# Start-up loads of a two-layer GNN kernel rearranged over the two hardware DMA queues, with a separate index buffer for the first two edge turns

A Trainium2 kernel in raw Bass, reviewed for correctness before it was run.

## The reference

~~~python
import numpy as np
import jax
import jax.numpy as jnp
def _softmax(x, axis=-1):
    return jax.nn.softmax(x, axis=axis)
def _gelu(x):
    return jax.nn.gelu(x, approximate=True)
def _silu(x):
    return jax.nn.silu(x)
def _sigmoid(x):
    return jax.nn.sigmoid(x)
def _layernorm(x, axis=-1, eps=1e-05):
    m = jnp.mean(x, axis=axis, keepdims=True)
    v = jnp.var(x, axis=axis, keepdims=True)
    return (x - m) / jnp.sqrt(v + eps)
def _scatter_add(tgt, idx, src, axis=0):
    return tgt.at[idx].add(src)
def _segment_sum(src, seg, n):
    return jax.ops.segment_sum(src, seg, n)
kernel_name = 'mk_gnn_preln_d2_gnn_r8_997d68'
def setup_inputs(seed: int=0):
    np.random.seed(seed)
    _w = jnp.asarray
    def _rec_inputs():
        import jax
        import jax.numpy as jnp
        _gk = jax.random.key(seed)
        x = -0.000202 + 1 * jax.random.normal(jax.random.fold_in(_gk, 1), (6250, 128), jnp.float32)
        src = jax.random.randint(jax.random.fold_in(_gk, 2), (100000,), 0, 6250, jnp.int32)
        dst = jnp.minimum((6250 * jax.random.uniform(jax.random.fold_in(_gk, 3), (100000,)) ** 2.0).astype(jnp.int32), 49999)
        _o = jnp.argsort(dst, stable=True)
        src = src[_o]
        dst = dst[_o]
        edge_attr_128 = 7.68618e-05 + 1.00005 * jax.random.normal(jax.random.fold_in(_gk, 11), (100000, 128), jnp.float32)
        return (x, src, dst, edge_attr_128)
    x, src, dst, edge_attr_128 = _rec_inputs()
    def _L0_gnn_setup():
        import jax, jax.numpy as jnp
        import numpy as np
        N_NODES = 6250
        BN_EPS = 1e-05
        def _gine_layer(x, src, dst, edge_attr, W1l, b1l, gl, bl, W2l, b2l):
            msg = jax.nn.relu(x[src] + edge_attr)
            agg = jax.ops.segment_sum(msg, dst, num_segments=N_NODES)
            h = (x + agg) @ W1l + b1l
            mu = jnp.mean(h, axis=0)
            var = jnp.mean(jnp.square(h - mu), axis=0)
            h = (h - mu) * jax.lax.rsqrt(var + BN_EPS) * gl + bl
            h = jax.nn.relu(h)
            h = jax.nn.relu(h @ W2l + b2l)
            return jax.nn.relu(h)
        key = jax.random.key(seed)
        ks = jax.random.split(key, 10)
        n, e, d, L = (N_NODES, 62500, 128, 2)
        x = jax.random.normal(ks[0], (n, d), dtype=jnp.float32)
        edge_index = jax.random.randint(ks[1], (2, e), 0, n, dtype=jnp.int64)
        edge_attr = jax.random.normal(ks[2], (e, d), dtype=jnp.float32)
        W1 = jax.random.normal(ks[3], (L, d, d), dtype=jnp.float32) * 0.05
        b1 = jax.random.normal(ks[4], (L, d), dtype=jnp.float32) * 0.02
        gamma = 1.0 + 0.1 * jax.random.normal(ks[5], (L, d), dtype=jnp.float32)
        beta = 0.1 * jax.random.normal(ks[6], (L, d), dtype=jnp.float32)
        W2 = jax.random.normal(ks[7], (L, d, d), dtype=jnp.float32) * 0.05
        b2 = jax.random.normal(ks[8], (L, d), dtype=jnp.float32) * 0.02
        return {'x': x, 'edge_index': edge_index, 'edge_attr': edge_attr, 'W1': W1, 'b1': b1, 'gamma': gamma, 'beta': beta, 'W2': W2, 'b2': b2}
    _L0_gnn_all = _L0_gnn_setup()
    _L0_gnn_in = {k: v for k, v in _L0_gnn_all.items() if k in ('W1', 'b1', 'gamma', 'beta', 'W2', 'b2')}
    del _L0_gnn_all
    def _L1_gnn_setup():
        import jax, jax.numpy as jnp
        import numpy as np
        N_NODES = 6250
        N_EDGES = 100000
        D = 128
        def _gin_conv(x, edge_index, wA, bA, wB, bB, eps):
            src, dst = (edge_index[0], edge_index[1])
            agg = jax.ops.segment_sum(x[src], dst, num_segments=x.shape[0])
            h = (1.0 + eps) * x + agg
            h = jax.nn.relu(h @ wA.T + bA) @ wB.T + bB
            return h
        key = jax.random.key(seed)
        ks = jax.random.split(key, 8)
        std = 1.0 / np.sqrt(D)
        inp = {'features': jax.random.normal(ks[0], (N_NODES, D), dtype=jnp.float32), 'edge_index': jax.random.randint(ks[1], (2, N_EDGES), 0, N_NODES, dtype=jnp.int64), 'w1a': jax.random.normal(ks[2], (D, D), dtype=jnp.float32) * std, 'b1a': jnp.zeros((D,), dtype=jnp.float32), 'w1b': jax.random.normal(ks[3], (D, D), dtype=jnp.float32) * std, 'b1b': jnp.zeros((D,), dtype=jnp.float32), 'eps1': jnp.float32(0.0), 'w2a': jax.random.normal(ks[4], (D, D), dtype=jnp.float32) * std, 'b2a': jnp.zeros((D,), dtype=jnp.float32), 'w2b': jax.random.normal(ks[5], (D, D), dtype=jnp.float32) * std, 'b2b': jnp.zeros((D,), dtype=jnp.float32), 'eps2': jnp.float32(0.0)}
        return inp
    _L1_gnn_all = _L1_gnn_setup()
    _L1_gnn_in = {k: v for k, v in _L1_gnn_all.items() if k in ('w1a', 'b1a', 'w1b', 'b1b', 'eps1', 'w2a', 'b2a', 'w2b', 'b2b', 'eps2')}
    del _L1_gnn_all
    return {'x': x, 'src': src, 'dst': dst, 'edge_attr_128': edge_attr_128, 'L0_gnn_W1': _L0_gnn_in['W1'], 'L0_gnn_b1': _L0_gnn_in['b1'], 'L0_gnn_gamma': _L0_gnn_in['gamma'], 'L0_gnn_beta': _L0_gnn_in['beta'], 'L0_gnn_W2': _L0_gnn_in['W2'], 'L0_gnn_b2': _L0_gnn_in['b2'], 'L1_gnn_w1a': _L1_gnn_in['w1a'], 'L1_gnn_b1a': _L1_gnn_in['b1a'], 'L1_gnn_w1b': _L1_gnn_in['w1b'], 'L1_gnn_b1b': _L1_gnn_in['b1b'], 'L1_gnn_eps1': _L1_gnn_in['eps1'], 'L1_gnn_w2a': _L1_gnn_in['w2a'], 'L1_gnn_b2a': _L1_gnn_in['b2a'], 'L1_gnn_w2b': _L1_gnn_in['w2b'], 'L1_gnn_b2b': _L1_gnn_in['b2b'], 'L1_gnn_eps2': _L1_gnn_in['eps2']}
def reference(x, src, dst, edge_attr_128, L0_gnn_W1, L0_gnn_b1, L0_gnn_gamma, L0_gnn_beta, L0_gnn_W2, L0_gnn_b2, L1_gnn_w1a, L1_gnn_b1a, L1_gnn_w1b, L1_gnn_b1b, L1_gnn_eps1, L1_gnn_w2a, L1_gnn_b2a, L1_gnn_w2b, L1_gnn_b2b, L1_gnn_eps2):
    import jax
    import jax.numpy as jnp
    def _L0_gnn_ref(x, edge_index, edge_attr, W1, b1, gamma, beta, W2, b2):
        import jax, jax.numpy as jnp
        import numpy as np
        N_NODES = 6250
        BN_EPS = 1e-05
        def _gine_layer(x, src, dst, edge_attr, W1l, b1l, gl, bl, W2l, b2l):
            msg = jax.nn.relu(x[src] + edge_attr)
            agg = jax.ops.segment_sum(msg, dst, num_segments=N_NODES)
            h = (x + agg) @ W1l + b1l
            mu = jnp.mean(h, axis=0)
            var = jnp.mean(jnp.square(h - mu), axis=0)
            h = (h - mu) * jax.lax.rsqrt(var + BN_EPS) * gl + bl
            h = jax.nn.relu(h)
            h = jax.nn.relu(h @ W2l + b2l)
            return jax.nn.relu(h)
        src, dst = (edge_index[0], edge_index[1])
        L = W1.shape[0]
        for l in range(L):
            x = _gine_layer(x, src, dst, edge_attr, W1[l], b1[l], gamma[l], beta[l], W2[l], b2[l])
        return x
    def _L1_gnn_ref(features, edge_index, w1a, b1a, w1b, b1b, eps1, w2a, b2a, w2b, b2b, eps2):
        import jax, jax.numpy as jnp
        import numpy as np
        N_NODES = 6250
        N_EDGES = 100000
        D = 128
        def _gin_conv(x, edge_index, wA, bA, wB, bB, eps):
            src, dst = (edge_index[0], edge_index[1])
            agg = jax.ops.segment_sum(x[src], dst, num_segments=x.shape[0])
            h = (1.0 + eps) * x + agg
            h = jax.nn.relu(h @ wA.T + bA) @ wB.T + bB
            return h
        x = jax.nn.relu(_gin_conv(features, edge_index, w1a, b1a, w1b, b1b, eps1))
        x = _gin_conv(x, edge_index, w2a, b2a, w2b, b2b, eps2)
        return x
    edge_index = jnp.stack([src, dst])
    h = jnp.maximum(_layernorm(x, axis=-1), 0.0)
    x = x + _L0_gnn_ref(h, edge_index, edge_attr_128, L0_gnn_W1, L0_gnn_b1, L0_gnn_gamma, L0_gnn_beta, L0_gnn_W2, L0_gnn_b2)
    h = jnp.maximum(_layernorm(x, axis=-1), 0.0)
    x = x + _L1_gnn_ref(h, edge_index, L1_gnn_w1a, L1_gnn_b1a, L1_gnn_w1b, L1_gnn_b1b, L1_gnn_eps1, L1_gnn_w2a, L1_gnn_b2a, L1_gnn_w2b, L1_gnn_b2b, L1_gnn_eps2)
    return x
_drawn_inputs = setup_inputs
def setup_inputs(seed=0):
    import zlib
    import numpy as np
    out = dict(_drawn_inputs(seed))
    spreads = {'L1_gnn_b1a': (0.0, 0.8),
     'L1_gnn_b1b': (0.0, 0.447),
     'L1_gnn_b2a': (0.0, 0.8),
     'L1_gnn_b2b': (0.0, 0.8)}
    factors = {'edge_attr_128': 8.0,
     'L0_gnn_b1': 8.0,
     'L0_gnn_gamma': 6.108,
     'L0_gnn_beta': 2.954,
     'L0_gnn_b2': 3.635}
    for name, (base, spread) in spreads.items():
        noise = np.random.default_rng([zlib.crc32(name.encode()), seed]).standard_normal(out[name].shape)
        drawn = base * np.exp(spread * noise) if base else spread * noise
        out[name] = jnp.asarray(drawn.astype(out[name].dtype))
    for name, factor in factors.items():
        out[name] = (out[name] * factor).astype(out[name].dtype)
    return out
~~~

## The kernel before

This version passed the check below.

Parts that the change does not touch are left out, as marked.

~~~python
from contextlib import ExitStack
from itertools import accumulate, groupby
from math import sqrt
import concourse.bass as bass
from concourse import mybir
ALU = mybir.AluOpType
ACT = mybir.ActivationFunctionType
AX_X = mybir.AxisListType.X
F32 = mybir.dt.float32
I32 = mybir.dt.int32
I16 = mybir.dt.int16
F16 = mybir.dt.float16
BF16 = mybir.dt.bfloat16
U8 = mybir.dt.uint8
P = 128
NODES = 6250
EDGES = 100000
D = 128
ROW_BYTES = 4 * D
EPP = 4
SUP = P * EPP
SUPERS = -(-EDGES // SUP)
TAIL_START = EDGES - SUP
OVERLAP = SUPERS * SUP - EDGES
SLOTS = 4
TURNS = SUPERS // SLOTS
HALVES = (range(0, 2), range(2, SLOTS))
WINDOWS = len(HALVES)
PAIRED = SUPERS // 2
WIN = 160
BLOCKS = -(-NODES // P)
PADDED = BLOCKS * P
ACC = PADDED + WIN
GB = 4
GROUPS = -(-BLOCKS // GB)
FIRST = P
SECOND = SUPERS - FIRST
LAST_BLOCK = NODES - (BLOCKS - 1) * P
SKIP = 34
COUNTED = SKIP * SLOTS
CHUNKS = COUNTED * EPP
CW = 38
HALF = P // 2
HALVES_OF = 2 * CHUNKS
CB = BLOCKS * CW
CBANKS = -(-CB // 512)
IOTA = (CB // 2 + 3) // 4 * 4
CELL_PARTS = ((0, IOTA), (IOTA, CB))
# ... lines 49 to 63 left out
UNIT_SIZES = unit_sizes()
UNITS = len(UNIT_SIZES)
UNIT_END = list(accumulate(UNIT_SIZES))
UNIT_OF = [k for k, n in enumerate(UNIT_SIZES) for _ in range(n)]
PIECES = [[(0, P)] if UNIT_OF[2 * c] == UNIT_OF[2 * c + 1] else [(0, HALF), (HALF, P)] for c in range(CHUNKS)]
USED_AFTER = list(accumulate(map(len, PIECES)))
UNIT_USED = [USED_AFTER[(e - 1) // 2] - e % 2 for e in UNIT_END]
UNIT_RUNS = []
# ... lines 72 to 74 left out
KEPT_TURNS = TURNS - SKIP
LEFT_PAIRS = KEPT_TURNS // 2
UPG = 12
KEPT = (LEFT_PAIRS + 1) * UPG
RING = 3
XG = 3
CELL_RING = 6
EDGE_TURNS = 2 * TURNS
RAW_TURNS = 2
ROW_SLOT = 2
ROW_TURNS = (13, 22, 30, 39, TURNS - 1)
ROW_START = 3
BY_SYNC = 11
ACT_GROUPS = ((1, 1), (1, 1))
BY_ACT = sum(map(sum, ACT_GROUPS))
ROW_STEP = BY_SYNC + BY_ACT
ROW_LOAD = 4
RAW_CHUNKS = SLOTS * EPP
LAYER_UNITS = [min((k for k in range(UNITS) if UNIT_END[k] % 2 == 0), key=lambda k: abs(UNIT_END[k] - CHUNKS)) + 1, UNITS]
LAYER_CHUNKS = [0] + [UNIT_END[k - 1] // 2 for k in LAYER_UNITS]
COUNT_TURNS = TURNS - 1 - RAW_TURNS
# ... lines 96 to 100 left out
def slot_chunks(n, u):
    chunks = turn_chunks(n)
    return [c for i, c in enumerate(chunks) if 1 + i * (SLOTS - 1) // len(chunks) == u]
def units_in(chunks):
    return [UNIT_OF[e] for c in chunks for e in (2 * c, 2 * c + 1) if e + 1 in UNIT_END]
def row_work(t):
    first = (t - ROW_START) * ROW_STEP
    return [divmod(i, P) for i in range(first, first + ROW_STEP) if 0 <= i < len(ROW_TURNS) * P]
def row_runs(work, most):
    runs = []
    for k, p in work:
        if runs and runs[-1][0] == k and p % 8 and runs[-1][2] < most:
            runs[-1][2] += 1
        else:
            runs.append([k, p, 1])
    return runs
def row_buffer(layer, k):
    return (layer * len(ROW_TURNS) + k) % 2
def buffer_free(layer, k):
    i = layer * len(ROW_TURNS) + k - 2
    if i >= 0:
        return (i // len(ROW_TURNS) * TURNS + ROW_TURNS[i % len(ROW_TURNS)]) * SLOTS + ROW_SLOT + 1
    return (RAW_TURNS + 2) * SLOTS if k else 0
def by_rows(n, u):
    return u == ROW_SLOT and n % TURNS in ROW_TURNS
def landed(n, u):
    return sum(not by_rows(t, u) for t in range(n % XG, n + 1, XG))
# ... lines 128 to 131 left out
MOST_CHUNKS = max(len(turn_chunks(n)) for n in range(EDGE_TURNS))
MOST_HOTS = max(len(turn_chunks(n)) + len(parted(turn_chunks(n))) for n in range(EDGE_TURNS))
SPLIT = [(0, 13), (13, 25), (25, 37), (37, BLOCKS)]
HALF_B = SPLIT[1][1]
PARTS = 3
LN_EPS = 1e-5
BN_EPS = 1e-5
LAYERS = 4
assert TURNS % 2 == 1 and 2 * SLOTS * EPP * WIN <= CELL_RING * CB
assert SUPERS % SLOTS == 0 and OVERLAP % EPP == 0 and SECOND <= P
assert FIRST <= COUNTED < SUPERS and UNITS == KEPT and KEPT_TURNS % 2 == 1 and SKIP % 2 == 0
assert CB % 2 == 0 and CB - IOTA <= IOTA <= 1024 and MOST_CHUNKS <= CELL_RING and EPP * D == 512
assert CBANKS == 4 and UPG * CW <= 512 and HALF_B * UPG >= CELL_RING * BLOCKS // 2
def group_blocks(g):
    return range(g * GB, min((g + 1) * GB, BLOCKS))
def group_cols(g):
    return g * GB * P, len(group_blocks(g)) * P
def real_cols(g):
    c0, n = group_cols(g)
    return min(n, NODES - c0)
def gnn_kernel(nc, x, src, dst, edge_attr, W1, b1, gamma, beta, W2, b2,
               w1a, b1a, w1b, b1b, eps1, w2a, b2a, w2b, b2b, eps2, out):
    with ExitStack() as ctx:
        ctx.enter_context(nc.allow_non_contiguous_dma(reason="columns of biases"))
        def sb(name, shape, dt=F32):
            return ctx.enter_context(nc.sbuf_tensor(name, shape, dt))
        def sem(name):
            return ctx.enter_context(nc.semaphore(name))
        count_store = nc.dram_tensor("count_store", [KEPT, P, CB], F16, kind="Internal").ap()
        table = nc.dram_tensor("node_table", [PADDED, D], F32, kind="Internal").ap()
# ... lines 162 to 176 left out
        hid = sb("hid", [P, PADDED])
        raw = hid[:, 0:4 * SUP].bitcast(I32).rearrange("p (t e) -> p t e", t=4)
        flt = hid[:, 4 * SUP:8 * SUP].rearrange("p (t e) -> p t e", t=4)
        src_c = hid[:, 8 * SUP:8 * SUP + CHUNKS].bitcast(I32).rearrange("p (s j) -> p s j", j=EPP)
        src_hi = hid[:, 8 * SUP + CHUNKS:8 * SUP + 2 * CHUNKS].bitcast(I32).rearrange("p (s j) -> p s j", j=EPP)
        edge_cell = hid[:, 8 * SUP:8 * SUP + CHUNKS]
        RAW0 = 8 * SUP + 3 * CHUNKS + SUPERS
        raw_stats = hid[:, RAW0:RAW0 + 6 * RAW_CHUNKS].rearrange("p (c k) -> p c k", k=6)
        raw_tmp = hid[:, RAW0 + 6 * RAW_CHUNKS:RAW0 + 9 * RAW_CHUNKS].rearrange("p (k c) -> p k c", k=3)
# ... lines 186 to 189 left out
        win_stat = sb("win_stat", [P, 2, 3])
        src_all = sb("src_all", [P, SUPERS + SLOTS, EPP], I32)
        loc_all = sb("loc_all", [P, SUPERS, EPP])
        base_f = hid[0:1, 8 * SUP + 3 * CHUNKS:8 * SUP + 3 * CHUNKS + SUPERS]
        pair_f = sb("pair_f", [1, PAIRED])
        spare = hid[0:1, 0:4 * SUP]
        unit_f = spare[:, 0:KEPT]
        unit_i = sb("unit_i", [1, KEPT], I32)
        shift_f = spare[:, SUP:SUP + SUPERS]
        last_f = spare[:, SUP + SUPERS:SUP + 2 * SUPERS]
        pair_last_f = spare[:, 0:PAIRED]
        reached_f = spare[:, PAIRED:PAIRED + BLOCKS]
        chunk_f = spare[:, SUP + 2 * SUPERS:SUP + 2 * SUPERS + HALVES_OF]
        cell_shift_f = chunk_f
        plan_f = sb("plan_f", [1, 4])
        plan_i = sb("plan_i", [1, 4], I32)
        use_counts = sb("use_counts", [P, 1])
        fit_max = sb("fit_max", [P, 1])
        cell_all = sb("cell_all", [P, CHUNKS])
        src_lo_all = sb("src_lo_all", [P, CHUNKS])
        rows_x = sb("rows_x", [P, BLOCKS, D])
        rows_h = sb("rows_h", [P, BLOCKS, D])
        acc = sb("acc", [P, ACC])
        hid_rows = hid[:, :].rearrange("p (b d) -> p b d", d=D)
        ln_tmp = sb("ln_tmp", [P, 3, BLOCKS])
        ln_neg_mean = sb("ln_neg_mean", [P, BLOCKS])
        ln_var = sb("ln_var", [P, BLOCKS])
        ln_rstd = sb("ln_rstd", [P, BLOCKS])
        bn_stats = sb("bn_stats", [P, GROUPS, 6])
        bn_mv = sb("bn_mv", [P, 2])
        bn_std = sb("bn_std", [P, 1])
        bn_scale = sb("bn_scale", [P, 1])
        bn_shift = sb("bn_shift", [P, 1])
        bn_tmp = sb("bn_tmp", [P, 1])
        idx = sb("idx", [P, 2, SLOTS, EPP], I32)
        xg = sb("xg", [P, XG, SLOTS, EPP, D])
        first_i = sb("first_i", [1, 2, WINDOWS], I32)
        hot = hid[:, 0:2 * SLOTS * EPP * WIN].rearrange("p (q u j w) -> p q u j w", q=2, u=SLOTS, j=EPP)
        late_hot = rows_h[:, :, :].rearrange("p b d -> p (b d)")[:, 0:2 * SLOTS * EPP * WIN].rearrange(
            "p (q c w) -> p q c w", q=2, w=WIN)
        cell_room = sb("cell_room", [P, max(UPG * HALF_B * CW, CELL_RING * CB)], F16)
        last_hot = cell_room[:, 0:2 * SLOTS * EPP * WIN].bitcast(F32).rearrange("p (u j w) -> p u j w", u=SLOTS, j=EPP)
        cells = cell_room[:, 0:CELL_RING * CB].rearrange("p (r c) -> p r c", c=CB)
        counts = [cell_room[:, 0:UPG * HALF_B * CW].rearrange("p (s c) -> p s c", s=UPG),
                  hid[:, :].bitcast(F16)[:, 0:UPG * (BLOCKS - HALF_B) * CW].rearrange("p (s c) -> p s c", s=UPG)]
        row_slot = sb("row_slot", [P, EPP * D])
        row_slots = [row_slot[:, :], hid[:, PADDED - EPP * D:PADDED]]
        product = row_slot[:, 0:UPG * CW].rearrange("p (s c) -> p s c", s=UPG)
        count_out = sb("count_out", [P, 2, CB], F16)
        xp_room = sb("xp_room", [P, BLOCKS * PARTS * D], BF16)
        xp = xp_room[:, :].rearrange("p (b q d) -> p b q d", q=PARTS, d=D)
        w_rows = xp_room[:, 0:8 * D].bitcast(F32).rearrange("p (k d) -> p k d", d=D)
# ... lines 242 to 247 left out
        psG = ctx.enter_context(nc.psum_tensor("psG", [P, 4, 512], F32))
        psA = ctx.enter_context(nc.psum_tensor("psA", [P, 4, 512], F32))
        iota_bank = psG[:, 2, :].bitcast(I16)
        ea_stage = psG[:, 3, 0:EPP * D]
        params_loaded = sem("params_loaded")
        x_loaded = [sem(f"x_loaded{g}") for g in range(GROUPS)]
        src_loaded = sem("src_loaded")
        dst_loaded = sem("dst_loaded")
        consts_made = sem("consts_made")
        pad_cleared = sem("pad_cleared")
        weights_turned = sem("weights_turned")
        weights_ready = sem("weights_ready")
        src_float = sem("src_float")
        src_cells = sem("src_cells")
        src_turned = sem("src_turned")
        src_ready = sem("src_ready")
        loc_float = sem("loc_float")
        loc_turned = sem("loc_turned")
# ... lines 266 to 300 left out
        resid_ready = sem("resid_ready")
        hi_ready = sem("hi_ready")
        rest_ready = sem("rest_ready")
        mid_ready = sem("mid_ready")
        parts_ready = sem("parts_ready")
        firsts_ready = [sem(f"firsts_ready{q}") for q in range(2)]
        slots_opened = sem("slots_opened")
        bn_step = sem("bn_step")
        out_written = sem("out_written")
        raw_var_ready = sem("raw_var_ready")
        raw_std_ready = sem("raw_std_ready")
        raw_centred = sem("raw_centred")
        raw_step = sem("raw_step")
        gathered = [[sem(f"gathered{q}_{u}") for u in range(SLOTS)] for q in range(XG)]
        rows_listed = sem("rows_listed")
        rows_scaled = sem("rows_scaled")
        row_landed = [sem(f"row_landed{k}") for k in range(len(ROW_TURNS))]
        ea_staged = sem("ea_staged")
        ea_loaded = [sem(f"ea_loaded{t}") for t in range(RING)]
        summed = sem("summed")
        msg_ready = sem("msg_ready")
        firsts_set = [sem(f"firsts_set{q}") for q in range(2)]
        hot_set = [sem(f"hot_set{q}") for q in range(2)]
        scattered = [sem(f"scattered{q}") for q in range(2)]
        window_added = sem("window_added")
        windows_opened = sem("windows_opened")
        windows_cleared = sem("windows_cleared")
        edges_added = sem("edges_added")
        src_hot_ready = sem("src_hot_ready")
        parts_hot = sem("parts_hot")
        cells_ready = sem("cells_ready")
# ... lines 332 to 343 left out
        LG = GROUPS
        PARAMS = 16 * (2 * 6 + 4 + 3 + 1 + 2)
        CENTRED = (GROUPS - 4, GROUPS)
        LAG = 2
        NSPLIT = len(SPLIT)
        CHUNK_ROWS = ((0, FIRST), (1, COUNTED - FIRST))
        STAT_COLS = ((0, 0, 0, 3, 2, 0), (1, 0, 3, 1, 0, 256), (2, 1, 0, 1, 1, 256), (3, 1, 1, 3, 3, 0))
        CHUNK_COLS = (((0, 0), (3, 400)), ((2, 0), (3, 432)))
# ... lines 352 to 359 left out
        def attributes_of(n):
            e0 = n % TURNS * SLOTS * SUP
            e1 = min(e0 + (SLOTS - 1) * SUP, TAIL_START)
            return (n % RING,
                    edge_attr[e0:e0 + (SLOTS - 1) * SUP, :].rearrange("(u p j) d -> p u (j d)", p=P, j=EPP),
                    edge_attr[e1:e1 + SUP, :].rearrange("(p j) d -> p (j d)", j=EPP))
        def row_bytes(offset):
            return table.rearrange("(o n) d -> o (n d)", o=1).bitcast(U8)[:, bass.DynSlice(offset, ROW_BYTES)]
        def row_list(k, p, n):
            part, at = 16 * k + p // 8, p % 8 * EPP
            return idx[part:part + 1, :, :, :].rearrange("p q u j -> p (q u j)")[:, at:at + n * EPP]
        def uses_before(layer, q, pairs):
            return (layer - 2) * (pairs + (1 - q))
        def groups_before(layer, pairs):
            return (layer - 2) * (pairs + 1)
        def spare_sets(layer, q):
            return 1 if layer == 1 and q == (TURNS - 1) % 2 else 0
        def pair_adds(rounds):
            return rounds * (2 * WINDOWS) + UPG
        def adds_before(layer, pairs, rounds):
            return (layer - 2) * (pairs * pair_adds(rounds) + rounds * WINDOWS + (2 * WINDOWS + UPG))
        block = ctx.enter_context(nc.Block())
        @block.sync
        def _(sp):
            def load_indices(arr, k, loaded):
                half = FIRST * SUP
                sp.dma_start(raw[:, k, :], arr[0:half].rearrange("(s e) -> s e", e=SUP)).then_inc(loaded, 16)
                sp.dma_start(raw[0:SECOND - 1, k + 1, :],
                             arr[half:half + (SECOND - 1) * SUP].rearrange("(s e) -> s e", e=SUP)).then_inc(loaded, 16)
                sp.dma_start(raw[SECOND - 1:SECOND, k + 1, :],
                             arr[TAIL_START:EDGES].rearrange("(s e) -> s e", s=1)).then_inc(loaded, 16)
            load_indices(src, 0, src_loaded)
            sp.wait_ge(pad_cleared, 1)
            for g in range(GROUPS):
                b0, nb = g * GB, len(group_blocks(g))
                if g < GROUPS - 1:
                    sp.dma_start(rows_x[:, b0:b0 + nb, :],
                                 x[b0 * P:(b0 + nb) * P, :].rearrange("(b p) d -> p b d", p=P)).then_inc(x_loaded[g], 16)
                else:
                    sp.dma_start(rows_x[0:LAST_BLOCK, b0, :], x[b0 * P:NODES, :]).then_inc(x_loaded[g], 16)
            load_indices(dst, 2, dst_loaded)
            for l in range(2):
                sp.dma_start(w_first[:, l, :], W1[l]).then_inc(params_loaded, 16)
                sp.dma_start(w_second[:, l, :], W2[l]).then_inc(params_loaded, 16)
                for dst_col, a in ((bias_first[:, l:l + 1], b1), (bias_second[:, l:l + 1], b2),
                                   (bn_gamma[:, l:l + 1], gamma), (bn_beta[:, l:l + 1], beta)):
                    sp.dma_start(dst_col, a[l:l + 1, :].rearrange("o d -> d o")).then_inc(params_loaded, 16)
            for k, a in enumerate((w1a, w1b, w2a, w2b)):
                sp.dma_start(w_rows[:, k, :], a).then_inc(params_loaded, 16)
            for dst_col, a in ((bias_first[:, 2:3], b1a), (bias_second[:, 2:3], b1b), (bias_first[:, 3:4], b2a)):
                sp.dma_start(dst_col, a.rearrange("(d o) -> d o", o=1)).then_inc(params_loaded, 16)
            sp.dma_start(bias_last[:, :], b2b.rearrange("(o d) -> o d", o=1).broadcast_to((P, D))).then_inc(params_loaded, 16)
            for k, a in enumerate((eps1, eps2)):
                sp.dma_start(eps_col[:, k:k + 1],
                             a.rearrange("(o e) -> o e", o=1).broadcast_to((P, 1))).then_inc(params_loaded, 16)
            for k, used in enumerate(ROW_TURNS):
                e0 = (used * SLOTS + ROW_SLOT) * SUP
                sp.dma_start(idx[16 * k:16 * (k + 1), :, :, :].rearrange("p q u j -> p (q u j)"),
                             src[e0:e0 + SUP].rearrange("(p e) -> p e", p=16)).then_inc(rows_listed, 16)
            def load_turn(n):
                t, slots, last = attributes_of(n)
                sp.dma_start(ea[:, t, 0:SLOTS - 1, :, :].rearrange("p u j d -> p u (j d)"), slots).then_inc(ea_loaded[t], 16)
                sp.dma_start(ea[:, t, SLOTS - 1, :, :].rearrange("p j d -> p (j d)"), last).then_inc(ea_loaded[t], 16)
            def gather_rows(layer, t):
                for k, p, groups in row_runs(row_work(t)[0:BY_SYNC], ROW_LOAD):
                    if p < ROW_STEP:
                        sp.wait_ge(table_written, 16 * GROUPS * (layer + 1))
                        sp.wait_ge(summed, buffer_free(layer, k))
                    _, rows = nc.values_load_multi_w_load_instructions(
                        row_list(k, p, groups), [mybir.EngineType.SP], min_val=0, max_val=(NODES - 1) * ROW_BYTES,
                        skip_runtime_bounds_check_because="the load checks its address against the table itself")
                    for i, row in enumerate(rows):
                        r, j = p + i // EPP, i % EPP
                        sp.dma_start(row_slots[row_buffer(layer, k)][r:r + 1, j * D:(j + 1) * D].bitcast(U8),
                                     row_bytes(row)).then_inc(row_landed[k], 16)
            def store_table(version):
                for g in range(GROUPS):
                    b0, nb = g * GB, len(group_blocks(g))
                    sp.wait_ge(rows_ready, version * LG + g + 1)
                    sp.dma_start(table_b[:, b0:b0 + nb, :], rows_h[:, b0:b0 + nb, :]).then_inc(table_written, 16)
            def edges(layer):
                for n in range(layer * TURNS, (layer + 1) * TURNS):
                    gather_rows(layer, n % TURNS)
            def load_half(layer, k, h):
                group = 0 if isinstance(k, int) else sp.snap(k * use).with_bounds(min_val=0, max_val=LEFT_PAIRS)
                n = sp.snap(k + groups_before(layer, pairs) + 1)
                b = (slice(0, HALF_B * CW), slice(HALF_B * CW, CB))[h]
                sp.wait_ge(counts_used[h], n)
                sp.dma_start(counts[h][:, :, :],
                             count_store[bass.DynSlice(group * UPG, UPG), :, b].rearrange("s p c -> p s c")
                             ).then_inc(counts_loaded[h], 16)
            def load_counts(layer):
                sp.wait_ge(parts_ready, (layer - 1) * NSPLIT)
                load_half(layer, 0, 1)
                with sp.Fori(0, pairs) as k:
                    load_half(layer, k + 1, 0)
                    load_half(layer, k + 1, 1)
            load_turn(0)
            store_table(0)
            for n in range(1, RING):
                load_turn(n)
            rounds = load_rounds(sp)
            sp.wait_ge(rows_scaled, 1)
            edges(0)
            store_table(1)
            edges(1)
            skipped, pairs, use = load_plan(sp)
            sp.wait_ge(cells_used, USED_AFTER[-1])
            sp.wait_ge(hot_set[1], sp.snap(rounds * TURNS + 1))
            for h in range(2):
                sp.wait_ge(count_stored[h], 16 * len(range(h, UNITS, 2)))
            load_half(2, 0, 0)
            store_table(2)
            load_counts(2)
            load_half(3, 0, 0)
            store_table(3)
            load_counts(3)
            for g in range(GROUPS):
                b0, nb = g * GB, len(group_blocks(g))
                sp.wait_ge(rows_ready, LAYERS * LG + g + 1)
                if g < GROUPS - 1:
                    sp.dma_start(out[b0 * P:(b0 + nb) * P, :].rearrange("(b p) d -> p b d", p=P),
                                 rows_h[:, b0:b0 + nb, :]).then_inc(out_written, 16)
                else:
                    sp.dma_start(out[b0 * P:NODES, :], rows_h[0:LAST_BLOCK, b0, :]).then_inc(out_written, 16)
            sp.wait_ge(out_written, 16 * GROUPS)
        @block.gpsimd
        def _(pool):
            nc.gpsimd.memset(rows_x[:, BLOCKS - 1, :], 0.0).then_inc(pad_cleared, 1)
            nc.gpsimd.memset(acc[:, PADDED:ACC], 0.0).then_inc(consts_made, 1)
            nc.gpsimd.memset(small_eps[:, :], LN_EPS).then_inc(consts_made, 1)
            nc.gpsimd.memset(ident[:, :], 0.0).then_inc(consts_made, 1)
            pool.wait_ge(consts_made, 3)
            nc.gpsimd.affine_select(out=ident[:, :], in_=ident[:, :], compare_op=ALU.not_equal, fill=1.0,
                                    base=0, pattern=[[-1, P]], channel_multiplier=1).then_inc(consts_made, 1)
            nc.gpsimd.iota(iota_c[:, :], pattern=[[1, IOTA]], base=0, channel_multiplier=0).then_inc(more_consts, 1)
            nc.gpsimd.iota(round_off[:, :], pattern=[[WIN, BLOCKS + 1]], base=0, channel_multiplier=0,
                           allow_small_or_imprecise_dtypes=True).then_inc(more_consts, 1)
            nc.gpsimd.memset(ones_row[:, :], 1.0).then_inc(more_consts, 1)
            nc.gpsimd.memset(half_rows[:, 0, 0:HALF], 1.0).then_inc(more_consts, 1)
            nc.gpsimd.memset(half_rows[:, 0, HALF:P], 0.0).then_inc(more_consts, 1)
            nc.gpsimd.memset(half_rows[:, 1, 0:HALF], 0.0).then_inc(more_consts, 1)
            nc.gpsimd.memset(half_rows[:, 1, HALF:P], 1.0).then_inc(more_consts, 1)
            pool.wait_ge(src_ready, 2)
            for layer in range(2):
                if layer == 1:
                    pool.wait_ge(table_written, 16 * GROUPS * 2)
                for n in range(layer * TURNS, (layer + 1) * TURNS):
                    if n == RAW_TURNS:
                        pool.wait_ge(table_written, 16 * GROUPS)
                    for u in range(SLOTS):
                        if by_rows(n, u):
                            continue
                        h = u // len(HALVES[0])
                        if n >= XG and u == min(v for v in HALVES[h] if not by_rows(n, v)):
                            pool.wait_ge(summed, (n - XG) * SLOTS + HALVES[h][-1] + 1)
                        for j in range(EPP):
                            s = (n % TURNS) * SLOTS + u
                            nc.gpsimd.indirect_dma_start(
                                xg[:, n % XG, u, j, :], None, x if n < RAW_TURNS else table,
                                bass.IndirectOffsetOnAxis(ap=src_all[:, s, j:j + 1], axis=0),
                            ).then_inc(gathered[n % XG][u], 16)
            rounds = load_rounds(pool)
            skipped, pairs, use = load_plan(pool)
            for layer in range(2, LAYERS):
                pool.wait_ge(table_written, 16 * GROUPS * (layer + 1))
                def turn(k, q):
                    m = pool.snap(k + uses_before(layer, q, pairs))
                    pool.wait_ge(idx_ready[q], pool.snap(k + groups_before(layer, pairs) + 1))
                    pool.wait_ge(reduced[q], pool.snap(m * rounds + 1))
                    pool.sem_inc(slots_opened, 1)
                    for u in range(SLOTS):
                        for j in range(EPP):
                            nc.gpsimd.indirect_dma_start(
                                xg[:, q, u, j, :], None, table,
                                bass.IndirectOffsetOnAxis(ap=idx[:, q, u, j:j + 1], axis=0),
                            ).then_inc(row_gathered[q][u // len(HALVES[0])], 16)
                with pool.Fori(0, pairs) as k:
                    turn(k, 0)
                    turn(k, 1)
                turn(pairs, 0)
        @block.scalar
        def _(act):
            act.sem_inc(products_out, 1)
            for half in range(2):
                rows = (FIRST, SECOND)[half]
                act.wait_ge(src_turned, half + 1)
                act.copy(src_all[:, half * FIRST:half * FIRST + rows, :].rearrange("p s j -> p j s"),
                         psG[:, half, :].rearrange("p (j s) -> p j s", j=EPP)[:, :, 0:rows]).then_inc(src_ready, 1)
            def norm_rows(q, version):
                act.wait_ge(ln_var_ready, q + 1)
                act.activation(ln_rstd[:, :], ln_var[:, :], ACT.Sqrt, bias=small_eps[:, 0:1]).then_inc(ln_std_ready, 1)
                if version > 0:
                    act.wait_ge(table_written, 16 * LG * version)
                for g in range(CENTRED[q]):
                    for b in group_blocks(g):
                        last = act.activation(rows_h[:, b, :], rows_x[:, b, :], ACT.Relu, bias=ln_neg_mean[:, b:b + 1])
                    last.then_inc(centred, 1)
            def centre_raw(n):
                act.wait_ge(raw_var_ready, n + 1)
# ... lines 560 to 581 left out
            def stage_attributes(i):
# ... lines 583 to 585 left out
                act.copy(ea_stage, ea[:, n % RING, u, :, :].rearrange("p j d -> p (j d)")).then_inc(ea_staged, 1)
            loaded = []
            def gather_rows(layer, n, u):
                half, second = divmod(u, 2)
                at = BY_SYNC + sum(map(sum, ACT_GROUPS[:half]))
                most = sum(ACT_GROUPS[half])
                if not second:
                    loaded.clear()
                    for k, p, groups in row_runs(row_work(n % TURNS)[at:at + most], most):
                        if p < ROW_STEP:
                            act.wait_ge(table_written, 16 * GROUPS * (layer + 1))
                            act.wait_ge(summed, buffer_free(layer, k))
                        _, rows = nc.values_load_multi_w_load_instructions(
                            row_list(k, p, groups), [mybir.EngineType.Activation], min_val=0, max_val=(NODES - 1) * ROW_BYTES,
                            skip_runtime_bounds_check_because="the load checks its address against the table itself")
                        loaded.extend((k, p + i // EPP, i % EPP, row) for i, row in enumerate(rows))
                first = ACT_GROUPS[half][0] * EPP
                for k, r, j, row in loaded[first:] if second else loaded[:first]:
                    act.dma_start(row_slots[row_buffer(layer, k)][r:r + 1, j * D:(j + 1) * D].bitcast(U8),
                                  row_bytes(row)).then_inc(row_landed[k], 16)
            def messages(n, slots):
                half = ea[:, n % RING, slots[0]:slots[-1] + 1, :, :].rearrange("p u j d -> p (u j d)")
                act.activation(half, half, ACT.Relu).then_inc(msg_ready, 1)
            def edges(layer):
                start = RAW_TURNS if layer == 0 else layer * TURNS
                for n in range(layer * TURNS, start):
                    for slots in HALVES:
# ... lines 613 to 618 left out
                for n in range(start, (layer + 1) * TURNS):
                    for slots in HALVES:
                        for u in slots:
# ... lines 622 to 625 left out
                            if u == slots[-1]:
                                messages(n, slots)
                            if u == (SLOTS - 1 if n == RAW_TURNS else 1):
                                load_behind(n - 1)
                            units_out(slot_chunks(n, u))
                            gather_rows(layer, n, u)
            def first_indices(layer):
                if layer == 2:
                    act.wait_ge(src_ready, 2)
                    act.copy(src_all[:, SUPERS:SUPERS + SLOTS, :],
                             src_all[:, bass.DynSlice((skipped * SLOTS), SLOTS), :]).then_inc(src_ready, 1)
                    act.wait_ge(src_ready, 3)
                for q in range(2):
                    s = act.snap((skipped + q) * SLOTS).with_bounds(min_val=0, max_val=SUPERS - SLOTS)
                    act.copy(idx[:, q, :, :], src_all[:, bass.DynSlice(s, SLOTS), :]).then_inc(idx_ready[q], 1)
            def counted_edges(layer):
                def next_indices(k, q):
# ... lines 643 to 645 left out
                    s = act.snap((2 * k + skipped + (q + 2)) * SLOTS).with_bounds(min_val=0, max_val=SUPERS)
                    act.copy(idx[:, q, :, :], src_all[:, bass.DynSlice(s, SLOTS), :]).then_inc(idx_ready[q], 1)
                def product_out(k, adds):
                    g = act.snap(k + groups_before(layer, pairs))
# ... lines 650 to 734 left out
        def _(dve):
# ... lines 736 to 741 left out
            halves = ((0, FIRST), (1, SECOND))
            dve.wait_ge(src_loaded, 48)
            for h, rows in halves:
                nc.vector.tensor_copy(flt[0:rows, h, :], raw[0:rows, h, :]).then_inc(src_float, 1)
            def stats_of(g):
                for b in group_blocks(g):
# ... lines 748 to 853 left out
            def chunk_rows(n):
# ... lines 855 to 860 left out
                elif hots(n) > 2:
                    dve.wait_ge(cells_used, USED_AFTER[[c for t in range(n - RAW_TURNS) for c in turn_chunks(t)][-1]])
                def rows_hot(at, c0, c1):
                    return nc.vector.tensor_tensor(
# ... lines 865 to 884 left out
            def slot_sum(n, u):
                dve.wait_ge(ea_staged, (n - RAW_TURNS) * SLOTS + u + 1)
                rows = xg[:, n % XG, u, :, :].rearrange("p j d -> p (j d)")
                if by_rows(n, u):
                    k = ROW_TURNS.index(n % TURNS)
                    rows = row_slots[row_buffer(n // TURNS, k)]
                    dve.wait_ge(row_landed[k], 16 * SUP * (n // TURNS + 1))
                else:
                    dve.wait_ge(gathered[n % XG][u], 16 * EPP * landed(n, u))
# ... lines 894 to 1003 left out
            def mlp(layer):
# ... lines 1005 to 1041 left out
                else:
                    behind = LAG + 1
                    for g in range(GROUPS + (behind if layer == 2 else 0)):
# ... lines 1045 to 1050 left out
                        if layer == 2 and g >= behind:
                            c0, w = group_cols(g - behind)
                            dve.wait_ge(rows_turned, layer * LG + g - behind + 1)
                            nc.vector.tensor_scalar(acc[:, c0:c0 + w], acc[:, c0:c0 + w], one_eps[:, 1:2], None,
                                                    ALU.mult).then_inc(acc_scaled, 1)
            dve.wait_ge(pad_cleared, 1)
            for g in range(GROUPS):
                dve.wait_ge(x_loaded[g], 16)
                last = stats_of(g)
            link(last)
            norm_rows(0)
            dve.wait_ge(dst_loaded, 48)
            for h, rows in halves:
                f = flt[0:rows, 2 + h, :]
# ... lines 1065 to 1151 left out
            for k in range(2):
                link(nc.vector.tensor_scalar(one_eps[:, k:k + 1], eps_col[:, k:k + 1], 1.0, None, ALU.add))
            dve.wait_ge(rows_listed, 16 * len(ROW_TURNS))
            listed = idx[0:16 * len(ROW_TURNS), :, :, :].rearrange("p q u j -> p (q u j)")
            nc.vector.tensor_scalar(listed, listed, ROW_BYTES.bit_length() - 1, None, ALU.logical_shift_left
# ... lines 1157 to 1181 left out
        def _(pe):
# ... lines 1183 to 1195 left out
            turn_indices(0, src_float, 0, src_turned)
            pe.wait_ge(src_ready, 2)
            def turn_rows(q):
                for g in range(GROUPS):
# ... lines 1200 to 1318 left out
            def second_product(layer, g):
                c0, w = group_cols(g)
                pe.wait_ge(act_ready if layer < 2 else hid_ready, layer * LG + g + 1)
                if g >= 4:
                    pe.wait_ge(next_ready, layer * LG + g - 3)
# ... lines 1324 to 1333 left out
            def to_rows(layer, g, bank, banks):
                pe.wait_ge(next_ready, layer * LG + g + 1)
                if g >= banks:
                    pe.wait_ge(resid_ready if layer == 1 else rows_ready, {0: 1, 1: 0, 2: 3}[layer] * LG + g - banks + 1)
                else:
                    pe.wait_ge(hid_ready, (layer + 1) * LG if layer < 2 else layer * LG + g + 1)
                for k, b in enumerate(group_blocks(g)):
                    last = nc.tensor.transpose(psG[:, bank, k * P:(k + 1) * P], acc[:, b * P:(b + 1) * P], ident[:, :])
# ... lines 1342 to 1397 left out
_INS = ['x', 'src', 'dst', 'edge_attr_128', 'L0_gnn_W1', 'L0_gnn_b1', 'L0_gnn_gamma', 'L0_gnn_beta', 'L0_gnn_W2',
        'L0_gnn_b2', 'L1_gnn_w1a', 'L1_gnn_b1a', 'L1_gnn_w1b', 'L1_gnn_b1b', 'L1_gnn_eps1', 'L1_gnn_w2a',
        'L1_gnn_b2a', 'L1_gnn_w2b', 'L1_gnn_b2b', 'L1_gnn_eps2']
def kernel(**inputs):
# ... lines 1402 to 1407 left out
    for name in _INS:
        a = _np.ascontiguousarray(_np.atleast_1d(_np.asarray(inputs[name])))
        arrays[f"in_{name}_dram"] = a
        args.append(nc.dram_tensor(f"in_{name}_dram", a.shape, _mybir.dt.from_np(a.dtype), kind="ExternalInput").ap())
    out = nc.dram_tensor("out_dram", (NODES, D), F32, kind="ExternalOutput").ap()
# ... lines 1413 to 1416 left out
~~~

## The change

The change shortens the start of the kernel. The source indices of the two raw turns are loaded straight into `raw_idx` in edge layout, so GPSIMD can gather raw rows of `x` without waiting for the transposed `src_all`. The load of `src` and the odd groups of `x` move to the Activation queue, beside the even groups on the sync queue. The node table is stored before the first edge attributes and the row lists are loaded, so that the table gathers can begin sooner.

~~~diff
--- before.py
+++ after.py
@@ -222,8 +222,9 @@
         bn_shift = sb("bn_shift", [P, 1])
         bn_tmp = sb("bn_tmp", [P, 1])
         idx = sb("idx", [P, 2, SLOTS, EPP], I32)
         xg = sb("xg", [P, XG, SLOTS, EPP, D])
+        raw_idx = sb("raw_idx", [P, RAW_TURNS, SLOTS, EPP], I32)
         first_i = sb("first_i", [1, 2, WINDOWS], I32)
         hot = hid[:, 0:2 * SLOTS * EPP * WIN].rearrange("p (q u j w) -> p q u j w", q=2, u=SLOTS, j=EPP)
         late_hot = rows_h[:, :, :].rearrange("p b d -> p (b d)")[:, 0:2 * SLOTS * EPP * WIN].rearrange(
             "p (q c w) -> p q c w", q=2, w=WIN)
@@ -312,8 +313,9 @@
         raw_centred = sem("raw_centred")
         raw_step = sem("raw_step")
         gathered = [[sem(f"gathered{q}_{u}") for u in range(SLOTS)] for q in range(XG)]
         rows_listed = sem("rows_listed")
+        raw_listed = [sem(f"raw_listed{n}") for n in range(RAW_TURNS)]
         rows_scaled = sem("rows_scaled")
         row_landed = [sem(f"row_landed{k}") for k in range(len(ROW_TURNS))]
         ea_staged = sem("ea_staged")
         ea_loaded = [sem(f"ea_loaded{t}") for t in range(RING)]
@@ -380,25 +382,26 @@
             return (layer - 2) * (pairs * pair_adds(rounds) + rounds * WINDOWS + (2 * WINDOWS + UPG))
         block = ctx.enter_context(nc.Block())
         @block.sync
         def _(sp):
-            def load_indices(arr, k, loaded):
-                half = FIRST * SUP
-                sp.dma_start(raw[:, k, :], arr[0:half].rearrange("(s e) -> s e", e=SUP)).then_inc(loaded, 16)
-                sp.dma_start(raw[0:SECOND - 1, k + 1, :],
-                             arr[half:half + (SECOND - 1) * SUP].rearrange("(s e) -> s e", e=SUP)).then_inc(loaded, 16)
-                sp.dma_start(raw[SECOND - 1:SECOND, k + 1, :],
-                             arr[TAIL_START:EDGES].rearrange("(s e) -> s e", s=1)).then_inc(loaded, 16)
-            load_indices(src, 0, src_loaded)
-            sp.wait_ge(pad_cleared, 1)
-            for g in range(GROUPS):
+            for n in range(RAW_TURNS):
+                e0 = n * SLOTS * SUP
+                sp.dma_start(raw_idx[:, n, :, :],
+                             src[e0:e0 + SLOTS * SUP].rearrange("(u p j) -> p u j", p=P, j=EPP)).then_inc(raw_listed[n], 16)
+            for g in range(0, GROUPS, 2):
                 b0, nb = g * GB, len(group_blocks(g))
                 if g < GROUPS - 1:
                     sp.dma_start(rows_x[:, b0:b0 + nb, :],
                                  x[b0 * P:(b0 + nb) * P, :].rearrange("(b p) d -> p b d", p=P)).then_inc(x_loaded[g], 16)
                 else:
+                    sp.wait_ge(pad_cleared, 1)
                     sp.dma_start(rows_x[0:LAST_BLOCK, b0, :], x[b0 * P:NODES, :]).then_inc(x_loaded[g], 16)
-            load_indices(dst, 2, dst_loaded)
+            half = FIRST * SUP
+            sp.dma_start(raw[:, 2, :], dst[0:half].rearrange("(s e) -> s e", e=SUP)).then_inc(dst_loaded, 16)
+            sp.dma_start(raw[0:SECOND - 1, 3, :],
+                         dst[half:half + (SECOND - 1) * SUP].rearrange("(s e) -> s e", e=SUP)).then_inc(dst_loaded, 16)
+            sp.dma_start(raw[SECOND - 1:SECOND, 3, :],
+                         dst[TAIL_START:EDGES].rearrange("(s e) -> s e", s=1)).then_inc(dst_loaded, 16)
             for l in range(2):
                 sp.dma_start(w_first[:, l, :], W1[l]).then_inc(params_loaded, 16)
                 sp.dma_start(w_second[:, l, :], W2[l]).then_inc(params_loaded, 16)
                 for dst_col, a in ((bias_first[:, l:l + 1], b1), (bias_second[:, l:l + 1], b2),
@@ -411,12 +414,8 @@
             sp.dma_start(bias_last[:, :], b2b.rearrange("(o d) -> o d", o=1).broadcast_to((P, D))).then_inc(params_loaded, 16)
             for k, a in enumerate((eps1, eps2)):
                 sp.dma_start(eps_col[:, k:k + 1],
                              a.rearrange("(o e) -> o e", o=1).broadcast_to((P, 1))).then_inc(params_loaded, 16)
-            for k, used in enumerate(ROW_TURNS):
-                e0 = (used * SLOTS + ROW_SLOT) * SUP
-                sp.dma_start(idx[16 * k:16 * (k + 1), :, :, :].rearrange("p q u j -> p (q u j)"),
-                             src[e0:e0 + SUP].rearrange("(p e) -> p e", p=16)).then_inc(rows_listed, 16)
             def load_turn(n):
                 t, slots, last = attributes_of(n)
                 sp.dma_start(ea[:, t, 0:SLOTS - 1, :, :].rearrange("p u j d -> p u (j d)"), slots).then_inc(ea_loaded[t], 16)
                 sp.dma_start(ea[:, t, SLOTS - 1, :, :].rearrange("p j d -> p (j d)"), last).then_inc(ea_loaded[t], 16)
@@ -453,10 +452,14 @@
                 load_half(layer, 0, 1)
                 with sp.Fori(0, pairs) as k:
                     load_half(layer, k + 1, 0)
                     load_half(layer, k + 1, 1)
+            store_table(0)
             load_turn(0)
-            store_table(0)
+            for k, used in enumerate(ROW_TURNS):
+                e0 = (used * SLOTS + ROW_SLOT) * SUP
+                sp.dma_start(idx[16 * k:16 * (k + 1), :, :, :].rearrange("p q u j -> p (q u j)"),
+                             src[e0:e0 + SUP].rearrange("(p e) -> p e", p=16)).then_inc(rows_listed, 16)
             for n in range(1, RING):
                 load_turn(n)
             rounds = load_rounds(sp)
             sp.wait_ge(rows_scaled, 1)
@@ -499,14 +502,16 @@
             nc.gpsimd.memset(half_rows[:, 0, 0:HALF], 1.0).then_inc(more_consts, 1)
             nc.gpsimd.memset(half_rows[:, 0, HALF:P], 0.0).then_inc(more_consts, 1)
             nc.gpsimd.memset(half_rows[:, 1, 0:HALF], 0.0).then_inc(more_consts, 1)
             nc.gpsimd.memset(half_rows[:, 1, HALF:P], 1.0).then_inc(more_consts, 1)
-            pool.wait_ge(src_ready, 2)
             for layer in range(2):
                 if layer == 1:
                     pool.wait_ge(table_written, 16 * GROUPS * 2)
                 for n in range(layer * TURNS, (layer + 1) * TURNS):
-                    if n == RAW_TURNS:
+                    if n < RAW_TURNS:
+                        pool.wait_ge(raw_listed[n], 16)
+                    elif n == RAW_TURNS:
+                        pool.wait_ge(src_ready, 2)
                         pool.wait_ge(table_written, 16 * GROUPS)
                     for u in range(SLOTS):
                         if by_rows(n, u):
                             continue
@@ -516,9 +521,9 @@
                         for j in range(EPP):
                             s = (n % TURNS) * SLOTS + u
                             nc.gpsimd.indirect_dma_start(
                                 xg[:, n % XG, u, j, :], None, x if n < RAW_TURNS else table,
-                                bass.IndirectOffsetOnAxis(ap=src_all[:, s, j:j + 1], axis=0),
+                                bass.IndirectOffsetOnAxis(ap=raw_idx[:, n, u, j:j + 1] if n < RAW_TURNS else src_all[:, s, j:j + 1], axis=0),
                             ).then_inc(gathered[n % XG][u], 16)
             rounds = load_rounds(pool)
             skipped, pairs, use = load_plan(pool)
             for layer in range(2, LAYERS):
@@ -540,8 +545,19 @@
                 turn(pairs, 0)
         @block.scalar
         def _(act):
             act.sem_inc(products_out, 1)
+            first_half = FIRST * SUP
+            act.dma_start(raw[:, 0, :], src[0:first_half].rearrange("(s e) -> s e", e=SUP)).then_inc(src_loaded, 16)
+            act.dma_start(raw[0:SECOND - 1, 1, :],
+                          src[first_half:first_half + (SECOND - 1) * SUP].rearrange("(s e) -> s e", e=SUP)
+                          ).then_inc(src_loaded, 16)
+            act.dma_start(raw[SECOND - 1:SECOND, 1, :],
+                          src[TAIL_START:EDGES].rearrange("(s e) -> s e", s=1)).then_inc(src_loaded, 16)
+            for g in range(1, GROUPS, 2):
+                b0, nb = g * GB, len(group_blocks(g))
+                act.dma_start(rows_x[:, b0:b0 + nb, :],
+                              x[b0 * P:(b0 + nb) * P, :].rearrange("(b p) d -> p b d", p=P)).then_inc(x_loaded[g], 16)
             for half in range(2):
                 rows = (FIRST, SECOND)[half]
                 act.wait_ge(src_turned, half + 1)
                 act.copy(src_all[:, half * FIRST:half * FIRST + rows, :].rearrange("p s j -> p j s"),
~~~

## The check

The check is the build for the chip, then a run in the instruction-level simulator with its race detector on. The run must end, and the outputs must be finite and agree with the reference within bounds. The ways it can end:

A. it passes
B. a data race: two accesses to the same memory (SBUF, PSUM or DRAM) that nothing orders, a PSUM bank conflict among them
C. a semaphore race: a wait that different increments can meet, or an increment or clear that is not ordered with a wait and can change what the wait sees
D. deadlock or hang: instructions wait on each other for ever, whether the build finds the cycle, the simulator stops, or the run times out
E. NaN or inf turns up in an output or on the way
F. wrong values: finite, but they differ from the reference by more than the check allows
G. a read of memory that was never written or still holds another tile's data, or an access out of bounds
H. the build refuses the kernel: no space, an operand or instruction that the hardware rules do not allow, or a check of the builder such as low-precision accumulation
I. the chip stops the program with an error

## The review, before the run

**Index layout of `raw_idx`.** The load is `src[e0:e0 + SLOTS * SUP].rearrange("(u p j) -> p u j", p=P, j=EPP)` with `e0 = n * 2048`. Element (p, u, j) is therefore edge `(4n+u)*512 + 4p + j`. That is the order `attributes_of` uses for `edge_attr`, and the order `row_list` implies. Turns 0 and 1 cover slots 0 to 7, far from the overlapping tail, and neither is in `ROW_TURNS`. The layout is safe.

**Order of `raw_idx`.** The sync queue writes each turn once with its own semaphore. GPSIMD waits `pool.wait_ge(raw_listed[n], 16)` before the gathers of turn n. Nothing writes the buffer again. The selection `n < RAW_TURNS` is false throughout layer 1, where n starts at 49.

**`src_all`.** Its first GPSIMD read is now turn 2, behind `pool.wait_ge(src_ready, 2)`. The third increment of `src_ready` comes in `first_indices(2)`, long after, so that wait cannot be met by it.

**Earlier gathers into `xg`.** Turns 0 and 1 use ring slots 0 and 1 for the first time, turn 2 uses slot 2, and reuse from turn 3 still waits on `summed`. Counts on `gathered` are unchanged. One transitive order is lost: `gathered` for the raw turns no longer implies `src_ready`. PE has its own `pe.wait_ge(src_ready, 2)`, and Activation performs the copies. A DVE reader of `src_all` would need an order behind the copies, and much of the DVE code is not shown.

**`rows_x`.** There are 13 groups. Sync takes 0, 2, …, 12 and Activation takes 1, 3, …, 11, so each `x_loaded[g]` gets 16 exactly once. The GPSIMD memset touches only block 48, which is group 12. That load still follows `sp.wait_ge(pad_cleared, 1)`. The other groups touch disjoint blocks.

**`raw` in `hid`.** The three `src` loads keep their destinations (rows 0–127 of plane 0, rows 0–66 and row 67 of plane 1). They give 48 on `src_loaded`, which is what DVE waits for. The `dst` planes 2 and 3 likewise give 48. Activation issues its DMAs before its first wait, `src_turned`, so they cannot be blocked by what they feed.

**Deadlock.** `store_table(0)` now precedes both `load_turn(0)` and the five `rows_listed` loads. It needs 13 increments of `rows_ready`. DVE calls `norm_rows(0)` before `dve.wait_ge(rows_listed, 16 * len(ROW_TURNS))`, with the `dst` work in between. The `dst` and parameter loads are still issued before the store. Activation's `norm_rows` for version 0 skips the `table_written` wait and needs only LN results. A cycle would arise if Activation consumed `ea_loaded[0]` before centring, or if DVE deferred part of the table scaling past the row list. The visible structure suggests neither.

**Row lists.** Five loads give 80, then DVE shifts by 9 bits and raises `rows_scaled`. Sync waits for it before `edges(0)`. `row_work` is empty for turns 0 to 2, so no row load needs the list earlier. Activation's wait for `rows_scaled` is not shown, but the change does not touch it.

**Edge attributes and aliases.** `load_turn(0)` only moves later, so no earlier reader is exposed. Its consumers wait on `ea_loaded`.

**Space and semaphores.** `raw_idx` costs 128 bytes per partition. `hid`, `rows_x`, `rows_h`, `acc`, `xg`, `cell_room` and `xp_room` alone take about 186 KB, and the heavy aliasing shows that SBUF is tight. The remaining room cannot be settled from the visible lines. Two more semaphores look affordable.

**Numerics.** Arithmetic and summation order are untouched.

The place that deserves the least trust is `store_table(0)` ahead of `load_turn(0)` and the row lists, because the engine order that makes it safe is partly hidden. The SBUF budget comes next.

Chances: A 80%, B 5%, C 2%, D 5%, E 0.5%, F 1%, G 1%, H 5%, I 0.5%.

Forecast: A

## The result

The version passed the check. It also gave the right result on a Trainium2 chip.

## Which parts matter

Each of these was run through the same check:

- the change without its part at lines 520 to 544 (from `bass.IndirectOffsetOnAxis(ap=src_all[:, s, j:j + 1], axis=0),`) of the kernel before: read memory that it had not written, or went out of bounds ("RuntimeError: Attempt to read data for sbuf tensor src_all (id: 24) accessed memory that's uninitialized")

## Why

As far as the printed code shows, the version holds because the moved loads still end at waits on their full counts, and the raw gathers, which now start early, have a new guard of their own.

**Raw gathers.** GPSIMD used to wait for `src_ready` before any gather. That wait now stands at `elif n == RAW_TURNS:`. For turns 0 and 1 the order comes from `pool.wait_ge(raw_listed[n], 16)`, and the indices come from `raw_idx[:, n, u, j:j + 1]`. The run with a part left out bears on this place. That part holds the index switch and the Activation queue's new loads. With the old index restored and the `src_ready` wait already moved, the first gathers of turn 0 read `src_all`. The tool stopped at "Attempt to read data for sbuf tensor src_all (id: 24) accessed memory that's uninitialized".

The wait therefore cannot move unless the index changes with it. That run also had no load of `src` into planes 0 and 1 of `raw`, and no load of the odd groups of `x`, so it does not show what the old index would do with the load in place; this was not run.

**Index layout.** `rearrange("(u p j) -> p u j", p=P, j=EPP)` puts edge `n*2048 + u*512 + 4p + j` at (p, u, j), the order in which `attributes_of` lays out the attributes. Turns 0 and 1 end at edge 4095, far below `TAIL_START` = 99488. Swapping p and u would give finite wrong values (not run).

**One semaphore per turn.** Both `raw_idx` loads can be in flight together. The Trainium skill, page "DMA: Bandwidth & Descriptors", says that two such DMAs on one semaphore can satisfy a wait before the first has landed. `raw_listed[n]` avoids this. The three `src` loads share `src_loaded`, but DVE waits for all 48.

**Groups of `x`.** `GROUPS` is 13, so sync takes 0, 2, …, 12 and Activation takes 1, 3, …, 11. Each `x_loaded[g]` reaches 16 once. The short last group is even, and only the sync loop has the `LAST_BLOCK` branch and the wait for `pad_cleared`. With an even number of groups the Activation loop would meet the last group and index past the rows of `x` (not run). The memset behind `pad_cleared` touches block 48 alone, so the other groups need no wait.

**Sync order.** `store_table(0)` now stands before `load_turn(0)` and the `rows_listed` loads. It waits for 13 increments of `rows_ready`. On DVE, `norm_rows(0)` stands before `dve.wait_ge(rows_listed, 16 * len(ROW_TURNS))`. If the last table scaling stood after that wait, sync would hold back the lists that DVE waits for. The run ended, so no such cycle exists. The five list loads give 80, and `sp.wait_ge(rows_scaled, 1)` still precedes `edges(0)`. `row_work` is empty before turn 3.

**Not settled by the printed code.** Many of the DVE and Activation lines between `norm_rows(0)` and the first staged attributes are left out. For those, the passing run with its race detector is the evidence. The accepted build shows that `raw_idx`, 128 bytes per partition, fits. No timing is shown, so whether the start became shorter is open.

## On a chip

This version also gave the right result on a Trainium2 chip, so the pass carried over in the run shown. DMA completion times vary, and one right result does not exhaust them. The protection is that the visible waits on the moved loads ask for full counts (16 on each `raw_listed[n]`, 48 on `src_loaded`), which rests on the code and on the skill's DMA page.

## The review in hindsight

The forecast was right. The deciding step paired the moved `src_ready` wait with the new guard `pool.wait_ge(raw_listed[n], 16)` and the `raw_idx` offset. It also checked that `raw_idx` has the edge order of the attributes. The run with a part left out failed on exactly the read that this pairing prevents.

The review listed groups 0 to 12 by queue and so saw that each `x_loaded[g]` is raised once. It did not say that the odd loop is safe only because 13 groups leave the short one on the sync queue. It also passed over why `raw_listed` is two semaphores and not one.

It gave its least trust to `store_table(0)` ahead of `load_turn(0)` and the row lists, and named two ways in which that could cycle. That was the fair place, since the engine code that settles it is left out. Its open question about SBUF room is closed by the build.

## What to carry to other kernels

When a wait is moved later, list every read and write that stood between its old and new place, with any order that other engines drew from them, and check that each one that shares bytes with other work is still ordered, for instance by a new source with its own wait, by another wait, or by the old wait put back. In the run above with the old index left in, those reads met memory that had never been written. Give DMAs that are in flight together separate semaphores, or wait for the sum of all of them. When loads are split over two queues, check that each semaphore still reaches exactly the count its wait expects and that the short last piece falls in the branch that handles it.
